# A change to a kernel

A Trainium2 kernel in raw Bass. Each change is traced through the code before it is run; then its result is given, and at the end why.

## The inputs

From the reference program:

~~~python
kernel_name = 'mk_vit_tower_postln_d1_tok_img256_r4_55465c'
~~~

The reference program's inputs, by name, type and shape:

~~~text
x: float32 [4, 1, 1024, 64]
L0_tok_d_gamma_batched: float32 [1024, 1024]
L0_tok_Wq: float32 [64, 64]
L0_tok_bq: float32 [64]
L0_tok_Wk: float32 [64, 64]
L0_tok_bk: float32 [64]
L0_tok_Wv: float32 [64, 64]
L0_tok_bv: float32 [64]
L0_tok_Wo: float32 [64, 64]
L0_tok_bo: float32 [64]
L0_tok_prelu_a: float32 []
L0_attn_W_in: float32 [64, 256]
L0_attn_b_in: float32 [256]
L0_attn_W_conv: float32 [128, 128]
L0_attn_b_conv: float32 [128]
L0_attn_A_log: float32 [128, 16]
L0_attn_W_bc: float32 [128, 32]
L0_attn_b_bc: float32 [32]
L0_attn_W_dt: float32 [128, 128]
L0_attn_b_dt: float32 [128]
L0_attn_W_out: float32 [128, 64]
L0_attn_b_out: float32 [64]
L0_ffn_route_id: int32 [64]
L0_ffn_Wi: float32 [128, 64]
L0_ffn_bi: float32 [128]
L0_ffn_Wr: float32 [2, 16, 128, 128]
L0_ffn_br: float32 [2, 16, 128]
L0_ffn_Ws: float32 [2, 1, 128, 128]
L0_ffn_bs: float32 [2, 1, 128]
L0_ffn_Wo: float32 [64, 128]
L0_ffn_bo: float32 [64]
~~~

## The kernel

This version passes the check below. Parts that the changes do not touch are left out, as marked.

~~~python
from contextlib import ExitStack
import concourse.bass as bass
from concourse import mybir
F32 = mybir.dt.float32
BF16 = mybir.dt.bfloat16
I32 = mybir.dt.int32
ALU = mybir.AluOpType
ACT = mybir.ActivationFunctionType
AX = mybir.AxisListType
P = 128
IMAGES = 4
T = 1024
D = 64
INNER = 128
STATES = 16
HID = 128
EXPERTS = 16
LAYERS = 2
HALF = T // 2
TILES = T // P
GROUPS = 64
GROUPS_IMG = GROUPS // IMAGES
GROUP = T // GROUPS_IMG
STEPS = STATES
EPS = 1e-5
USE_Q, USE_S, USE_CONV, USE_GATE, USE_BC, USE_DT = 0, 2, 18, 20, 22, 24
WORK_USES = 26
SCORES = []
# ... lines 29 to 31 left out
USE_YT, USE_OUT1, USE_X1, USE_H1, USE_F0, USE_L1, USE_L2, USE_OUT2 = 0, 2, 3, 4, 5, 7, 9, 11
TAIL_USES = 12
TAIL_SETUP = 2
EARLY, LATE = 0, 1
TAIL_AT = {
    (2, LATE): USE_YT, (3, LATE): USE_YT + 1, (4, LATE): USE_OUT1, (5, LATE): USE_X1, (9, LATE): USE_H1,
    (11, LATE): USE_F0, (12, LATE): USE_F0 + 1, (13, LATE): USE_L1, (14, LATE): USE_L1 + 1,
    (15, LATE): USE_L2, (16, LATE): USE_L2 + 1, (17, LATE): USE_OUT2,
}
LN_AT = (6, 18)
LAST_STEPS = LN_AT[1] + 4
PACK = [
    ("wqb", P), ("wkb", P), ("wvb", P), ("wo_tok", D), ("w_main_t", 2 * D), ("w_conv", INNER), ("b_main", 1),
    ("b_conv", 1), ("bo_tok", 1), ("prelu_a", 1), ("a_log", STATES),
    ("ident", P), ("w_gate", 2 * INNER), ("b_gate", 1), ("w_bc", 4 * 2 * STATES), ("b_bc", 1),
# ... lines 47 to 49 left out
PACK_AT = {}
PACK_COLS = 0
# ... lines 52 to 54 left out
PACK_FIRST = PACK_AT["ident"][0]
def vit_layer(nc, xT, gammaT, packed, routed_w, route, out):
    with ExitStack() as ctx:
        def sb(name, shape, dt=F32):
            return ctx.enter_context(nc.sbuf_tensor(name, shape, dt))
        def ps(name, shape):
            return ctx.enter_context(nc.psum_tensor(name, shape, F32))
        def sem(name):
            return ctx.enter_context(nc.semaphore(name))
# ... lines 64 to 66 left out
        group_w = sb("group_w", [P, GROUPS_IMG, LAYERS, HID])
# ... lines 68 to 81 left out
        qT = sb("qT", [P, T])
# ... lines 83 to 86 left out
        hT = sb("hT", [P, 2, HALF])
        bc = mixed[:, 0, :]
        xc = mixed[:, 1, :]
        gate = sb("gate", [P, 2, T])
        bc3 = sb("bc3", [P, 2, T], BF16)
# ... lines 92 to 98 left out
        y_t = sb("y_t", [P, T])
        h1T = y_t[:, 0:HALF]
        ln_x = sb("ln_x", [P, HALF])
        ln_q = sb("ln_q", [P, HALF])
        h1 = sb("h1", [P, HALF])
        h1b = sb("h1b", [P, HALF])
        f = sb("f", [P, T])
        yg = f
# ... lines 107 to 109 left out
        work = ps("work", [P, T])
        acc_r = ps("acc_r", [P, HALF])
        tail = ps("tail", [P, HALF])
        c_dram = nc.dram_tensor("c_dram", (IMAGES, STATES, T), F32, kind="Internal").ap()
        def const(name, rows=P, row0=0):
            at, cols = PACK_AT[name]
            return pack[row0:row0 + rows, at:at + cols]
        ident = const("ident")
# ... lines 118 to 127 left out
        s_wvo = sem("folded_weights_ready")
# ... lines 129 to 134 left out
        s_cw = sem("combined_weights_ready")
        s_gw = [sem(f"group_weights_loaded_{g}") for g in range(2)]
        work_full = sem("work_full")
        work_read = sem("work_read")
        tail_full = sem("tail_full")
        tail_read = sem("tail_read")
        v_full = sem("v_full")
        v_ready = sem("v_ready")
        gv_done = sem("mixed_used")
        prelu_part = sem("prelu_parts")
        h_ready = sem("h_ready")
        bc_hi = sem("bc_high_ready")
        bc_rest = sem("bc_rest_ready")
        bc_mid = sem("bc_middle_ready")
# ... lines 149 to 164 left out
        ln_cent = sem("ln_centred")
# ... lines 166 to 173 left out
        PHASES = range(-1, IMAGES + 2)
        def last_steps(p, n):
            return [(b, m) for b, m in ((p - 2, n + STEPS), (p - 1, n)) if 0 <= b < IMAGES and m < LAST_STEPS]
        def step_of(p, n):
            head = p + 1 if p + 1 < IMAGES else None
            scan = p if 0 <= p < IMAGES else None
            return head, scan, last_steps(p, n), STEPS * p + n
        def work_use(image, use):
            return WORK_USES * image + use
        def tail_use(image, use):
            return TAIL_SETUP + TAIL_USES * image + use
        def tail_to_read(n, half_step):
            return TAIL_AT.get((n, EARLY) if half_step == LATE else (n - 1, LATE))
        def bcast(ap, shape):
            return ap.unsqueeze(2).broadcast_to(shape)
        block = ctx.enter_context(nc.Block())
        @block.sync
        def _(sp):
# ... lines 192 to 196 left out
            def load_c(k):
                b, n = k // STEPS, k % STEPS
                if n == 0:
                    sp.wait_ge(c_stored, 16 * (b + 1))
                if k >= 4:
                    sp.wait_ge(hc_ready, k - 3)
                sp.dma_start(c_row[:, k % 4, :], c_dram[b, n, :].partition_broadcast(P)).then_inc(c_loaded[k % 4], 16)
            def load_group(b, g):
                if b >= 1:
                    sp.wait_ge(tail_full, tail_use(b - 1, USE_L2 + g // 8) + 1)
                e = sp.value_load(route_x[0:1, GROUPS_IMG * b + g:GROUPS_IMG * b + g + 1],
                                  min_val=0, max_val=EXPERTS)
                sp.dma_start(group_w[:, g, :, :].unsqueeze(2), expert_w[:, :, bass.ds(e, 1), :])\
                    .then_inc(s_gw[g // 8], 16)
            for p in PHASES:
                for n in range(STEPS):
# ... lines 213 to 222 left out
                    for b, m in last:
# ... lines 224 to 229 left out
                        if m == LN_AT[1] + 3:
                            sp.wait_ge(ln_out, 2 * b + 2)
                            for i in range(2):
                                sp.dma_start(out[b, i * HALF:(i + 1) * HALF, :].rearrange("(c t) d -> t c d", t=P),
                                             res[:, :].rearrange("p (c i d) -> p i c d", d=D, i=2)[:, i, :, :])\
                                    .then_inc(stored, 16)
            sp.wait_ge(stored, 32 * IMAGES)
        @block.tensor
        def _(pe):
            pe.wait_ge(s_pack, 16)
            nc.tensor.matmul(tail[:, 0:D], const("wvb", D), const("wo_tok", D), start=True, stop=True)
            nc.tensor.matmul(tail[:, D:D + P], const("wqb", D), const("wkb", D), start=True, stop=True)
            nc.tensor.matmul(tail[:, 192:192 + INNER], const("w_main_t"), const("w_conv"), start=True, stop=True)
            nc.tensor.matmul(tail[:, 320:321], const("w_conv"), const("b_main"), start=True, stop=True)\
                .then_inc(tail_full, 1)
            def begin_work(image, use):
                if work_use(image, use) >= 2:
                    pe.wait_ge(work_read, work_use(image, use) - 1)
            def begin_tail(image, use):
                pe.wait_ge(tail_read, tail_use(image, use))
            def project(image, use, weights, moving):
                for i in range(2):
                    begin_work(image, use + i)
                    nc.tensor.matmul(work[:, i * HALF:(i + 1) * HALF], weights, moving[:, i * HALF:(i + 1) * HALF],
                                     start=True, stop=True).then_inc(work_full, 1)
            def states_in(k):
                b, n = k // STEPS, k % STEPS
                if n == 0:
                    pe.wait_ge(bc_split, b + 1)
                    if b == 0:
                        pe.wait_ge(s_sel, 1)
                if k:
                    pe.wait_ge(ub_ready, k)
                for i in range(2):
                    mm = nc.tensor.matmul(b_row[:, i * HALF:(i + 1) * HALF], sel[:, n, :],
                                          bc3[:, b % 2, i * HALF:(i + 1) * HALF], start=True, stop=True)
                mm.then_inc(b_ready, 1)
            def states_out(k):
                b, n = k // STEPS, k % STEPS
                pe.wait_ge(hc_ready, k + 1)
                if n == 0 and b:
                    pe.wait_ge(y_read, b)
                for c in range(TILES):
                    mm = nc.tensor.matmul(acc_y[:, c * P:(c + 1) * P], hc[:, k % 2, c * P:(c + 1) * P], ident,
                                          start=(n == 0 and c % 4 == 0), stop=(n == STATES - 1), is_transpose=True,
                                          skip_group_check=True)
                mm.then_inc(hc_used, 1)
            def queries(b):
                pe.wait_ge(s_x, 16 * (b + 1))
                if b == 0:
                    pe.wait_ge(s_ones, 2)
                    pe.wait_ge(s_wvo, 5)
                project(b, USE_Q, wqk[:, :], x_in)
            def values(b):
                if b:
                    pe.wait_ge(prelu_part, 2 * b)
                for c in range(TILES):
                    mm = nc.tensor.matmul(acc_r[:, c * D:(c + 1) * D], x_in[:, c * P:(c + 1) * P],
                                          wvo[:, :], start=True, stop=True)
                mm.then_inc(v_full, 1)
            def head_part(b, n):
                for unit in SCORES[n - 1] if n else ():
                    j = unit // 2
                    if unit % 2 == 0:
                        continue
                    pe.wait_ge(work_read, work_use(b, USE_S + unit) + 1)
                    if j == 0:
                        pe.wait_ge(v_ready, b + 1)
                    for i in range(2):
                        mm = nc.tensor.matmul(acc_r[D * i:D * i + D, :], v_sb[:, j, :],
                                              mixed[:, j % 2, i * HALF:(i + 1) * HALF],
                                              start=(j == 0), stop=(j == TILES - 1), skip_group_check=True)
                    mm.then_inc(gv_done, 1)
            def scores(b, n):
                for unit in SCORES[n + 1] if n + 1 < STEPS else ():
                    j, i = unit // 2, unit % 2
                    begin_work(b, USE_S + unit)
                    if unit == 0:
                        pe.wait_ge(work_read, work_use(b, USE_S))
                    nc.tensor.matmul(work[:, i * HALF:(i + 1) * HALF], x_in[:, j * P:(j + 1) * P],
                                     qT[:, i * HALF:(i + 1) * HALF], start=True, stop=True).then_inc(work_full, 1)
                if n == 10:
                    gate_product(b)
                if n == 11:
                    pe.wait_ge(work_read, work_use(b, USE_CONV) + 2)
                    project(b, USE_BC, const("w_bc"), xc)
            def from_h(b, use, weights):
                for i in range(2):
                    begin_work(b, use + i)
                    nc.tensor.matmul(work[:, i * HALF:(i + 1) * HALF], weights(i), hT[:, b % 2, :],
                                     start=True, stop=True).then_inc(work_full, 1)
            def gate_product(b):
                if b == 0:
                    pe.wait_ge(s_pack2, 16)
                from_h(b, USE_GATE, lambda i: const("w_gate")[:, i * INNER:(i + 1) * INNER])
            def head_early(b, n):
                if n == 10:
                    pe.wait_ge(h_ready, b + 1)
                    from_h(b, USE_CONV, lambda i: w_mc[:, i, :])
                if n == 12:
                    project(b, USE_DT, const("w_dt"), xc)
            def last_part(b, n, half_step):
                use = TAIL_AT.get((n, half_step))
                if use is None:
                    return
                begin_tail(b, use)
                if use in (USE_YT, USE_YT + 1):
                    i = use - USE_YT
                    pe.wait_ge(y_read, b + 1)
                    for c in range(4 * i, 4 * i + 4):
                        mm = nc.tensor.transpose(tail[:, (c % 4) * P:(c % 4 + 1) * P], y_t[:, c * P:(c + 1) * P], ident)
                elif use == USE_OUT1:
                    pe.wait_ge(tail_read, tail_use(b, USE_YT) + 2)
                    for i in range(2):
                        mm = nc.tensor.matmul(tail[D * i:D * i + D, :], const("w_out"), yg[:, i * HALF:(i + 1) * HALF],
                                              start=True, stop=True, skip_group_check=True)
                elif use == USE_X1:
                    pe.wait_ge(tail_read, tail_use(b, USE_OUT1) + 1)
                    for c in range(TILES // 2):
                        mm = nc.tensor.transpose(tail[:, c * P:(c + 1) * P], yg[:, c * P:(c + 1) * P], ident)
                elif use == USE_H1:
                    pe.wait_ge(ln_out, 2 * b + 1)
                    for c in range(TILES // 2):
                        mm = nc.tensor.transpose(tail[:, c * P:(c + 1) * P], h1[:, c * P:(c + 1) * P], ident)
                elif use in (USE_F0, USE_F0 + 1):
                    i = use - USE_F0
                    mm = nc.tensor.matmul(tail[:, :], const("w_i", D, D * i), h1T[D * i:D * i + D, :],
                                          start=True, stop=True)
                elif use in (USE_L1, USE_L1 + 1, USE_L2, USE_L2 + 1):
                    layer, i = (use - USE_L1) // 2, (use - USE_L1) % 2
                    if layer == 0:
                        pe.wait_ge(s_gw[i], 16 * 8 * (b + 1))
                    for g in range(8 * i, 8 * i + 8):
                        mm = nc.tensor.matmul(tail[:, (g % 8) * GROUP:(g % 8 + 1) * GROUP], group_w[:, g, layer, :],
                                              f[:, g * GROUP:(g + 1) * GROUP], start=True, stop=True)
                elif use == USE_OUT2:
                    for c in range(TILES):
                        at = (2 * (c % 4) + c // 4) * D
                        mm = nc.tensor.matmul(tail[:, at:at + D], f[:, c * P:(c + 1) * P], const("w_o"),
                                              start=True, stop=True)
                mm.then_inc(tail_full, 1)
            queries(0)
            values(0)
            for p in PHASES:
                for n in range(STEPS):
                    head, scan, last, k = step_of(p, n)
                    if 0 <= k + 1 < STEPS * IMAGES:
# ... lines 377 to 393 left out
                    if p == -1 and n == 13:
                        pe.wait_ge(s_rt, 2)
                        pe.wait_ge(tail_read, 1)
                        for layer in range(LAYERS):
                            mm = nc.tensor.matmul(tail[:, layer * GROUPS:(layer + 1) * GROUPS],
                                                  const("b_r", EXPERTS)[:, layer * HID:(layer + 1) * HID],
                                                  onehot[:, :], start=True, stop=True)
                        mm.then_inc(tail_full, 1)
        @block.scalar
        def _(act):
# ... lines 404 to 407 left out
            act.wait_ge(s_pack, 16)
            nc.scalar.activation(neg_a[:, :], const("a_log"), ACT.Exp).then_inc(s_ea, 1)
            def decay_of(k):
                b, n = k // STEPS, k % STEPS
                if n == 0:
                    act.wait_ge(delta_ready, b + 1)
                    if b == 0:
                        act.wait_ge(s_na, 1)
                if k >= 2:
                    act.wait_ge(scan_done, k - 1)
                nc.scalar.activation(decay[:, k % 2, :], delta[:, b % 2, :], ACT.Exp, scale=neg_a[:, n:n + 1])\
                    .then_inc(decay_ready, 1)
            def halves(b, use, dst, func, **kw):
                for i in range(2):
                    act.wait_ge(work_full, work_use(b, use + i) + 1)
                    nc.scalar.activation(dst[:, i * HALF:(i + 1) * HALF], work[:, i * HALF:(i + 1) * HALF], func, **kw)\
                        .then_inc(work_read, 1)
            def gates(b):
                if b >= 2:
                    act.wait_ge(tail_read, tail_use(b - 2, USE_YT + 1) + 1)
                halves(b, USE_GATE, gate[:, b % 2, :], ACT.Silu, bias=const("b_gate"))
                act.preload_act_table_set("natural_log_exp_and_others")
            def queries(b):
                if b:
                    act.wait_ge(bc_split, b)
                halves(b, USE_Q, qT, ACT.Copy)
            def head_part(b, n):
                if n == 0:
                    act.wait_ge(v_full, b + 1)
                    nc.scalar.activation(v_sb[:, :, :], acc_r[:, :].rearrange("p (c d) -> p c d", d=D), ACT.Copy)\
                        .then_inc(v_ready, 1)
                if n == 10:
                    if b == 0:
                        act.wait_ge(s_wvo, 5)
                        act.wait_ge(s_pack2, 16)
                    halves(b, USE_CONV, xc, ACT.Silu, bias=b_mc[:, :])
                if n == 12:
                    act.wait_ge(work_read, work_use(b, USE_BC) + 2)
                    if b >= 2:
                        act.wait_ge(b_ready, STEPS * (b - 1))
                    nc.scalar.activation(bc3[:, b % 2, :], bc, ACT.Copy).then_inc(bc_hi, 1)
                if n == 13:
                    act.wait_ge(bc_rest, b + 1)
                    nc.scalar.activation(bc3[D:P, b % 2, :], qT[D:P, :], ACT.Copy).then_inc(bc_mid, 1)
                    if b >= 2:
                        act.wait_ge(decay_ready, STEPS * (b - 1))
                    for i in range(2):
                        act.wait_ge(sp_pos_ready, 2 * b + i + 1)
                        at = slice(i * HALF, (i + 1) * HALF)
                        nc.scalar.activation(delta[:, b % 2, at], work[:, at], ACT.Abs, bias=const("b_dt"))\
                            .then_inc(work_read, 1)
                    act.wait_ge(work_read, work_use(b, USE_DT) + 2)
                    nc.scalar.activation(delta[:, b % 2, :], delta[:, b % 2, :], ACT.Exp, scale=-1.0).then_inc(sp_step, 1)
            def last_part(b, n, half_step):
                if (n, half_step) == (1, LATE):
                    act.wait_ge(hc_used, STEPS * (b + 1))
                    nc.scalar.activation(y_t[:, :], acc_y[:, :], ACT.Copy).then_inc(y_read, 1)
                if half_step == LATE and n in LN_AT:
                    if n == LN_AT[0]:
                        act.wait_ge(tail_read, tail_use(b, USE_X1) + 1)
                    else:
                        act.wait_ge(ln_cent, b + 1)
                    if b:
                        act.wait_ge(stored, 32 * b)
                    nc.scalar.activation(ln_q[:, :], ln_x[:, :], ACT.Square).then_inc(ln_sq, 1)
                if half_step == EARLY and n - 2 in LN_AT:
                    count = 2 * b + LN_AT.index(n - 2)
                    act.wait_ge(ln_std, count + 1)
                    nc.scalar.activation(ln_s[:, 3, :], ln_s[:, 2, :], ACT.Ln).then_inc(ln_log, 1)
                    act.wait_ge(ln_log, 2 * count + 1)
                    nc.scalar.activation(ln_s[:, 3, :], ln_s[:, 3, :], ACT.Exp, scale=-0.5).then_inc(ln_log, 1)
                use = tail_to_read(n, half_step)
                if use == USE_H1:
                    act.wait_ge(tail_full, tail_use(b, use) + 1)
                    nc.scalar.activation(h1T, tail[:, :], ACT.Copy).then_inc(tail_read, 1)
                if use in (USE_F0, USE_F0 + 1):
                    i = use - USE_F0
                    act.wait_ge(tail_full, tail_use(b, use) + 1)
                    nc.scalar.activation(f[:, i * HALF:(i + 1) * HALF], tail[:, :], ACT.Relu, bias=const("b_i"))\
                        .then_inc(tail_read, 1)
                if use in (USE_L2, USE_L2 + 1):
                    layer, i = 1, use - USE_L2
                    act.wait_ge(tail_full, tail_use(b, use) + 1)
                    for g in range(8 * i, 8 * i + 8):
                        op = nc.scalar.activation(f[:, g * GROUP:(g + 1) * GROUP],
                                                  tail[:, (g % 8) * GROUP:(g % 8 + 1) * GROUP], ACT.Relu,
                                                  bias=group_b[:, layer, GROUPS_IMG * b + g:GROUPS_IMG * b + g + 1])
                    op.then_inc(tail_read, 1)
            queries(0)
            for p in PHASES:
                for n in range(STEPS):
                    head, scan, last, k = step_of(p, n)
                    if head is not None and n == 11:
                        gates(head)
                    if 0 <= k + 1 < STEPS * IMAGES:
                        decay_of(k + 1)
                    if head is not None and n == 14:
                        b = head
                        act.wait_ge(sp_step, 2 * b + 1)
                        nc.scalar.activation(delta[:, b % 2, :], delta[:, b % 2, :], ACT.Ln, bias=1.0).then_inc(sp_step, 1)
                        act.wait_ge(bc_rest2, head + 1)
                        nc.scalar.activation(bc3[96:P, head % 2, :], qT[96:P, :], ACT.Copy).then_inc(bc_split, 1)
                    for b, m in last:
                        last_part(b, m, EARLY)
# ... lines 512 to 518 left out
        def _(pool):
# ... lines 520 to 525 left out
            def combine_weights():
                pool.wait_ge(s_pack2, 16)
                for layer in range(LAYERS):
                    at = PACK_AT["w_s"][0] + layer * HID
                    nc.gpsimd.tensor_tensor(expert_w[:, layer, EXPERTS, :], pack[:, at:at + HID], ident, ALU.add)\
                        .then_inc(s_ws, 1)
                pool.wait_ge(s_ws, 2)
                pool.wait_ge(s_rw, 16)
                for layer in range(LAYERS):
                    w = expert_w[:, layer, 0:EXPERTS, :]
                    nc.gpsimd.tensor_tensor(w, w, expert_w[:, layer, EXPERTS, :].unsqueeze(1)
                                            .broadcast_to([P, EXPERTS, HID]), ALU.add).then_inc(s_cw, 1)
                pool.wait_ge(s_cw, 2)
                pool.sem_inc(s_cw, 1)
            def weigh(k):
                pool.wait_ge(scan_done, k + 1)
                pool.wait_ge(c_loaded[k % 4], 16 * (k // 4 + 1))
                if k >= 2:
                    pool.wait_ge(hc_used, k - 1)
                nc.gpsimd.tensor_tensor(hc[:, k % 2, :], h[:, k % 3, :], c_row[:, k % 4, :], ALU.mult)\
                    .then_inc(hc_ready, 1)
            def head_part(b, n):
                if n == 12:
                    pool.wait_ge(bc_hi, b + 1)
                    nc.gpsimd.tensor_tensor(qT[:, :], bc, bc3[:, b % 2, :], ALU.subtract).then_inc(bc_rest, 1)
                if n == 13:
                    pool.wait_ge(bc_mid, b + 1)
                    nc.gpsimd.tensor_tensor(qT[:, :], qT[:, :], bc3[:, b % 2, :], ALU.subtract).then_inc(bc_rest2, 1)
            def last_part(b, n):
                if n == 10:
                    pool.wait_ge(ln_out, 2 * b + 1)
                    if b:
                        pool.wait_ge(tail_read, tail_use(b - 1, USE_OUT2) + 1)
                    nc.gpsimd.tensor_tensor(h1b[:, :].rearrange("p (c d) -> p c d", d=D),
                                            h1[:, :].rearrange("p (c d) -> p c d", d=D),
                                            const("b_o").unsqueeze(1).broadcast_to([P, TILES, D]), ALU.add)\
                        .then_inc(h1b_ready, 1)
            for p in PHASES:
                for n in range(STEPS):
# ... lines 565 to 574 left out
        def _(dve):
# ... lines 576 to 578 left out
            nc.vector.memset(x_in[D:D + 1, :], 1.0).then_inc(s_ones, 1)
            dve.wait_ge(tail_full, 1)
            dve.wait_ge(s_pack, 16)
            nc.vector.tensor_copy(wqk[:, :], tail[:, D:D + P]).then_inc(s_wvo, 1)
            nc.vector.tensor_copy(wvo[:, :], tail[:, 0:D]).then_inc(s_wvo, 1)
            dve.wait_ge(s_mc0, 1)
            for i in range(2):
# ... lines 586 to 610 left out
            def group_bias():
                dve.wait_ge(tail_full, 2)
                for layer in range(LAYERS):
                    at = PACK_AT["b_s"][0] + layer
                    op = nc.vector.tensor_scalar(group_b[:, layer, :], tail[:, layer * GROUPS:(layer + 1) * GROUPS],
                                                 pack[:, at:at + 1], None, ALU.add)
                op.then_inc(tail_read, 1)
            def drive(k):
                b, n = k // STEPS, k % STEPS
                if n == 0:
                    dve.wait_ge(u_ready, b + 1)
                dve.wait_ge(b_ready, k + 1)
                if k >= 2:
                    dve.wait_ge(scan_done, k - 1)
                nc.vector.tensor_tensor(ub[:, k % 2, :], u[:, b % 2, :], b_row[:, :], ALU.mult).then_inc(ub_ready, 1)
            def scan_step(k):
                dve.wait_ge(ub_ready, k + 1)
                dve.wait_ge(decay_ready, k + 1)
                if k >= 3:
                    dve.wait_ge(hc_ready, k - 2)
                nc.vector.tensor_tensor_scan(h[:, k % 3, :], decay[:, k % 2, :], ub[:, k % 2, :], 0.0,
                                             ALU.mult, ALU.add).then_inc(scan_done, 1)
            def head_part(b, n):
                for unit in SCORES[n]:
# ... lines 635 to 639 left out
                    if b and unit == 0:
                        dve.wait_ge(bc_rest, b)
                        dve.wait_ge(c_stored, 16 * b)
                    if b and unit == 2:
# ... lines 644 to 646 left out
                    nc.vector.tensor_tensor(mixed[:, j % 2, at], gam[:, j, at], work[:, at], ALU.mult)\
                        .then_inc(work_read, 1)
            def prelu(b):
                dve.wait_ge(gv_done, TILES * (b + 1))
                for i, op in enumerate((ALU.min, ALU.max)):
                    nc.vector.tensor_scalar(pre[:, i, :], acc_r[:, :], const("bo_tok"), 0.0, ALU.add, op)\
                        .then_inc(prelu_part, 1)
                dve.wait_ge(prelu_part, 2 * b + 2)
                if b >= 2:
                    dve.wait_ge(tail_read, tail_use(b - 2, USE_OUT1) + 1)
                nc.vector.scalar_tensor_tensor(out=hT[:, b % 2, :], in0=pre[:, 0, :], scalar=const("prelu_a"),
                                               in1=pre[:, 1, :], op0=ALU.mult, op1=ALU.add).then_inc(h_ready, 1)
            def states(b):
                for i in range(2):
                    dve.wait_ge(work_full, work_use(b, USE_BC + i) + 1)
                    dve.wait_ge(work_read, work_use(b, USE_BC + i))
                    at = slice(i * HALF, (i + 1) * HALF)
                    nc.vector.tensor_scalar(bc[:, at], work[:, at], const("b_bc"), None, ALU.add).then_inc(work_read, 1)
            def step_sizes(b):
                if b:
                    dve.wait_ge(delta_ready, b)
                for i in range(2):
                    dve.wait_ge(work_full, work_use(b, USE_DT + i) + 1)
                    at = slice(i * HALF, (i + 1) * HALF)
                    nc.vector.tensor_scalar(sp_pos[:, at], work[:, at], const("b_dt"), 0.0, ALU.add, ALU.max)\
                        .then_inc(sp_pos_ready, 1)
            def rows(ap):
                return ap.rearrange("p (c d) -> p c d", d=D)
            def norm(count, part, dst, src=None):
                x3 = rows(ln_x[:, :])
                if part == 0:
                    nc.vector.tensor_reduce(ln_s[:, 0, :], src, AX.X, ALU.add).then_inc(ln_sum, 1)
                    dve.wait_ge(ln_sum, count + 1)
                    nc.vector.scalar_tensor_tensor(out=x3, in0=bcast(ln_s[:, 0, :], [P, TILES, D]), scalar=-1.0 / D,
                                                   in1=src, op0=ALU.mult, op1=ALU.add)\
                        .then_inc(tail_read if count % 2 == 0 else ln_cent, 1)
                if part == 1:
                    dve.wait_ge(ln_sq, count + 1)
                    nc.vector.tensor_reduce(ln_s[:, 1, :], rows(ln_q[:, :]), AX.X, ALU.add).then_inc(ln_var, 1)
                    dve.wait_ge(ln_var, count + 1)
                    nc.vector.tensor_scalar(ln_s[:, 2, :], ln_s[:, 1, :], 1.0 / D, EPS, ALU.mult, ALU.add)\
                        .then_inc(ln_std, 1)
                if part == 2:
                    v, r, t = ln_s[:, 2, :], ln_s[:, 3, :], ln_s[:, 4, :]
                    dve.wait_ge(ln_log, 2 * count + 2)
                    nc.vector.tensor_tensor(t, r, r, ALU.mult).then_inc(ln_pow, 1)
                    dve.wait_ge(ln_pow, 3 * count + 1)
                    nc.vector.scalar_tensor_tensor(out=t, in0=t, scalar=-0.5, in1=v, op0=ALU.mult, op1=ALU.mult)\
                        .then_inc(ln_pow, 1)
                    dve.wait_ge(ln_pow, 3 * count + 2)
                    nc.vector.scalar_tensor_tensor(out=r, in0=t, scalar=1.5, in1=r, op0=ALU.add, op1=ALU.mult)\
                        .then_inc(ln_pow, 1)
                    dve.wait_ge(ln_pow, 3 * count + 3)
                    nc.vector.tensor_tensor(dst, x3, bcast(ln_s[:, 3, :], [P, TILES, D]), ALU.mult).then_inc(ln_out, 1)
            def last_part(b, n, half_step):
                use = tail_to_read(n, half_step)
                if use in (USE_YT, USE_YT + 1):
                    at = slice((use - USE_YT) * HALF, (use - USE_YT + 1) * HALF)
                    dve.wait_ge(tail_full, tail_use(b, use) + 1)
                    dve.wait_ge(work_read, work_use(b, USE_GATE) + 2)
                    nc.vector.tensor_tensor(yg[:, at], gate[:, b % 2, at], tail[:, :], ALU.mult).then_inc(tail_read, 1)
                if use == USE_OUT1:
                    dve.wait_ge(tail_full, tail_use(b, use) + 1)
                    nc.vector.scalar_tensor_tensor(out=yg[:, 0:HALF], in0=tail[:, :], scalar=const("b_out"),
                                                   in1=hT[:, b % 2, :], op0=ALU.add, op1=ALU.add).then_inc(tail_read, 1)
                if use == USE_X1:
                    dve.wait_ge(tail_full, tail_use(b, use) + 1)
                    norm(2 * b, 0, None, rows(tail[:, :]))
                if use in (USE_L1, USE_L1 + 1):
                    i = use - USE_L1
                    dve.wait_ge(tail_full, tail_use(b, use) + 1)
                    for g in range(8 * i, 8 * i + 8):
                        at = GROUPS_IMG * b + g
                        op = nc.vector.tensor_scalar(f[:, g * GROUP:(g + 1) * GROUP],
                                                     tail[:, (g % 8) * GROUP:(g % 8 + 1) * GROUP],
                                                     group_b[:, 0, at:at + 1], 0.0, ALU.add, ALU.max)
                    op.then_inc(tail_read, 1)
                if use == USE_OUT2:
                    dve.wait_ge(tail_full, tail_use(b, use) + 1)
                    dve.wait_ge(h1b_ready, b + 1)
                    nc.vector.tensor_tensor(ln_x[:, :], tail[:, :], h1b[:, :], ALU.add).then_inc(tail_read, 1)
                    dve.wait_ge(tail_read, tail_use(b, use) + 1)
                    norm(2 * b + 1, 0, None, rows(ln_x[:, :]))
                if (n, half_step) == (LN_AT[0] + 1, LATE):
                    norm(2 * b, 1, None)
                if (n, half_step) == (LN_AT[0] + 3, EARLY):
                    if b:
                        dve.wait_ge(h1b_ready, b)
                    norm(2 * b, 2, rows(h1[:, :]))
                if (n, half_step) == (LN_AT[1] + 1, LATE):
                    norm(2 * b + 1, 1, None)
                if (n, half_step) == (LN_AT[1] + 3, EARLY):
                    norm(2 * b + 1, 2, rows(res[:, :]))
# ... lines 740 to 770 left out
def kernel(**inputs):
# ... lines 772 to 779 left out
    def place(name, value, row0=0, col0=0):
        at = PACK_AT[name][0] + col0
        packed[row0:row0 + value.shape[0], at:at + value.shape[1]] = value
# ... lines 783 to 809 left out
    for layer in range(LAYERS):
# ... lines 811 to 822 left out
    args = [nc.dram_tensor(name, v.shape, mybir.dt.from_np(v.dtype), kind="ExternalInput").ap()
            for name, v in arrays.items()]
    out = nc.dram_tensor("out", (IMAGES, T, D), F32, kind="ExternalOutput").ap()
# ... lines 826 to 829 left out
~~~

## The check

Each version is built for the chip and then run in the instruction-level simulator with its race detector on. The run must end, and the outputs must be finite and agree with the reference within bounds. A version can fail by a data race, a semaphore race, a deadlock, NaN or inf, wrong values, a read of memory that it has not written, or a refusal by the build. The simulator fills memory that was never written with NaN and refuses most reads of bytes that still belong to an earlier tile.

## Change 1, to the kernel above

~~~diff
--- before.py
+++ after.py
@@ -37,6 +37,11 @@
     (2, LATE): USE_YT, (3, LATE): USE_YT + 1, (4, LATE): USE_OUT1, (5, LATE): USE_X1, (9, LATE): USE_H1,
     (11, LATE): USE_F0, (12, LATE): USE_F0 + 1, (13, LATE): USE_L1, (14, LATE): USE_L1 + 1,
     (15, LATE): USE_L2, (16, LATE): USE_L2 + 1, (17, LATE): USE_OUT2,
+}
+TAIL_FROM = {
+    USE_OUT1: (USE_YT, USE_YT + 1), USE_X1: (USE_OUT1,), USE_F0: (USE_H1,), USE_F0 + 1: (USE_H1,),
+    USE_L1: (USE_F0,), USE_L1 + 1: (USE_F0 + 1,), USE_L2: (USE_L1,), USE_L2 + 1: (USE_L1 + 1,),
+    USE_OUT2: (USE_L2, USE_L2 + 1),
 }
 LN_AT = (6, 18)
 LAST_STEPS = LN_AT[1] + 4
@@ -138,6 +143,8 @@
         work_read = sem("work_read")
         tail_full = sem("tail_full")
         tail_read = sem("tail_read")
+        side_full = sem("side_full")
+        side_read = sem("side_read")
         v_full = sem("v_full")
         v_ready = sem("v_ready")
         gv_done = sem("mixed_used")
@@ -182,6 +189,18 @@
             return WORK_USES * image + use
         def tail_use(image, use):
             return TAIL_SETUP + TAIL_USES * image + use
+        def tail_at(image, use):
+            if image < IMAGES - 1:
+                return tail[:, :], tail_full, tail_read, tail_use(image, use)
+            if use % 2 == 0:
+                return tail[:, :], tail_full, tail_read, tail_use(image, use // 2)
+            return work[:, 0:HALF], side_full, side_read, use // 2
+        def tail_filled(image, use):
+            _, full, _, before = tail_at(image, use)
+            return full, before + 1
+        def tail_taken(image, use):
+            _, _, read, before = tail_at(image, use)
+            return read, before + 1
         def tail_to_read(n, half_step):
             return TAIL_AT.get((n, EARLY) if half_step == LATE else (n - 1, LATE))
         def bcast(ap, shape):
@@ -246,7 +265,14 @@
                 if work_use(image, use) >= 2:
                     pe.wait_ge(work_read, work_use(image, use) - 1)
             def begin_tail(image, use):
-                pe.wait_ge(tail_read, tail_use(image, use))
+                _, _, read, before = tail_at(image, use)
+                if before:
+                    pe.wait_ge(read, before)
+                else:
+                    pe.wait_ge(work_read, WORK_USES * IMAGES)
+                if image == IMAGES - 1:
+                    for source in TAIL_FROM.get(use, ()):
+                        pe.wait_ge(*tail_taken(image, source))
             def project(image, use, weights, moving):
                 for i in range(2):
                     begin_work(image, use + i)
@@ -278,10 +304,12 @@
                 pe.wait_ge(s_x, 16 * (b + 1))
                 if b == 0:
                     pe.wait_ge(s_ones, 2)
-                    pe.wait_ge(s_wvo, 5)
+                    pe.wait_ge(s_wvo, 1)
                 project(b, USE_Q, wqk[:, :], x_in)
             def values(b):
-                if b:
+                if b == 0:
+                    pe.wait_ge(s_wvo, 2)
+                else:
                     pe.wait_ge(prelu_part, 2 * b)
                 for c in range(TILES):
                     mm = nc.tensor.matmul(acc_r[:, c * D:(c + 1) * D], x_in[:, c * P:(c + 1) * P],
@@ -325,6 +353,8 @@
             def head_early(b, n):
                 if n == 10:
                     pe.wait_ge(h_ready, b + 1)
+                    if b == 0:
+                        pe.wait_ge(s_wvo, 4)
                     from_h(b, USE_CONV, lambda i: w_mc[:, i, :])
                 if n == 12:
                     project(b, USE_DT, const("w_dt"), xc)
@@ -333,41 +363,40 @@
                 if use is None:
                     return
                 begin_tail(b, use)
+                bank = tail_at(b, use)[0]
                 if use in (USE_YT, USE_YT + 1):
                     i = use - USE_YT
                     pe.wait_ge(y_read, b + 1)
                     for c in range(4 * i, 4 * i + 4):
-                        mm = nc.tensor.transpose(tail[:, (c % 4) * P:(c % 4 + 1) * P], y_t[:, c * P:(c + 1) * P], ident)
+                        mm = nc.tensor.transpose(bank[:, (c % 4) * P:(c % 4 + 1) * P], y_t[:, c * P:(c + 1) * P], ident)
                 elif use == USE_OUT1:
-                    pe.wait_ge(tail_read, tail_use(b, USE_YT) + 2)
                     for i in range(2):
-                        mm = nc.tensor.matmul(tail[D * i:D * i + D, :], const("w_out"), yg[:, i * HALF:(i + 1) * HALF],
+                        mm = nc.tensor.matmul(bank[D * i:D * i + D, :], const("w_out"), yg[:, i * HALF:(i + 1) * HALF],
                                               start=True, stop=True, skip_group_check=True)
                 elif use == USE_X1:
-                    pe.wait_ge(tail_read, tail_use(b, USE_OUT1) + 1)
                     for c in range(TILES // 2):
-                        mm = nc.tensor.transpose(tail[:, c * P:(c + 1) * P], yg[:, c * P:(c + 1) * P], ident)
+                        mm = nc.tensor.transpose(bank[:, c * P:(c + 1) * P], yg[:, c * P:(c + 1) * P], ident)
                 elif use == USE_H1:
                     pe.wait_ge(ln_out, 2 * b + 1)
                     for c in range(TILES // 2):
-                        mm = nc.tensor.transpose(tail[:, c * P:(c + 1) * P], h1[:, c * P:(c + 1) * P], ident)
+                        mm = nc.tensor.transpose(bank[:, c * P:(c + 1) * P], h1[:, c * P:(c + 1) * P], ident)
                 elif use in (USE_F0, USE_F0 + 1):
                     i = use - USE_F0
-                    mm = nc.tensor.matmul(tail[:, :], const("w_i", D, D * i), h1T[D * i:D * i + D, :],
+                    mm = nc.tensor.matmul(bank[:, :], const("w_i", D, D * i), h1T[D * i:D * i + D, :],
                                           start=True, stop=True)
                 elif use in (USE_L1, USE_L1 + 1, USE_L2, USE_L2 + 1):
                     layer, i = (use - USE_L1) // 2, (use - USE_L1) % 2
                     if layer == 0:
                         pe.wait_ge(s_gw[i], 16 * 8 * (b + 1))
                     for g in range(8 * i, 8 * i + 8):
-                        mm = nc.tensor.matmul(tail[:, (g % 8) * GROUP:(g % 8 + 1) * GROUP], group_w[:, g, layer, :],
+                        mm = nc.tensor.matmul(bank[:, (g % 8) * GROUP:(g % 8 + 1) * GROUP], group_w[:, g, layer, :],
                                               f[:, g * GROUP:(g + 1) * GROUP], start=True, stop=True)
                 elif use == USE_OUT2:
                     for c in range(TILES):
                         at = (2 * (c % 4) + c // 4) * D
-                        mm = nc.tensor.matmul(tail[:, at:at + D], f[:, c * P:(c + 1) * P], const("w_o"),
+                        mm = nc.tensor.matmul(bank[:, at:at + D], f[:, c * P:(c + 1) * P], const("w_o"),
                                               start=True, stop=True)
-                mm.then_inc(tail_full, 1)
+                mm.then_inc(tail_filled(b, use)[0], 1)
             queries(0)
             values(0)
             for p in PHASES:
@@ -424,7 +453,7 @@
                         .then_inc(work_read, 1)
             def gates(b):
                 if b >= 2:
-                    act.wait_ge(tail_read, tail_use(b - 2, USE_YT + 1) + 1)
+                    act.wait_ge(*tail_taken(b - 2, USE_YT + 1))
                 halves(b, USE_GATE, gate[:, b % 2, :], ACT.Silu, bias=const("b_gate"))
                 act.preload_act_table_set("natural_log_exp_and_others")
             def queries(b):
@@ -436,6 +465,8 @@
                     act.wait_ge(v_full, b + 1)
                     nc.scalar.activation(v_sb[:, :, :], acc_r[:, :].rearrange("p (c d) -> p c d", d=D), ACT.Copy)\
                         .then_inc(v_ready, 1)
+                if n == 9:
+                    act.preload_act_table_set("silu_and_others")
                 if n == 10:
                     if b == 0:
                         act.wait_ge(s_wvo, 5)
@@ -447,8 +478,6 @@
                         act.wait_ge(b_ready, STEPS * (b - 1))
                     nc.scalar.activation(bc3[:, b % 2, :], bc, ACT.Copy).then_inc(bc_hi, 1)
                 if n == 13:
-                    act.wait_ge(bc_rest, b + 1)
-                    nc.scalar.activation(bc3[D:P, b % 2, :], qT[D:P, :], ACT.Copy).then_inc(bc_mid, 1)
                     if b >= 2:
                         act.wait_ge(decay_ready, STEPS * (b - 1))
                     for i in range(2):
@@ -456,6 +485,8 @@
                         at = slice(i * HALF, (i + 1) * HALF)
                         nc.scalar.activation(delta[:, b % 2, at], work[:, at], ACT.Abs, bias=const("b_dt"))\
                             .then_inc(work_read, 1)
+                    act.wait_ge(bc_rest, b + 1)
+                    nc.scalar.activation(bc3[D:P, b % 2, :], qT[D:P, :], ACT.Copy).then_inc(bc_mid, 1)
                     act.wait_ge(work_read, work_use(b, USE_DT) + 2)
                     nc.scalar.activation(delta[:, b % 2, :], delta[:, b % 2, :], ACT.Exp, scale=-1.0).then_inc(sp_step, 1)
             def last_part(b, n, half_step):
@@ -464,7 +495,7 @@
                     nc.scalar.activation(y_t[:, :], acc_y[:, :], ACT.Copy).then_inc(y_read, 1)
                 if half_step == LATE and n in LN_AT:
                     if n == LN_AT[0]:
-                        act.wait_ge(tail_read, tail_use(b, USE_X1) + 1)
+                        act.wait_ge(*tail_taken(b, USE_X1))
                     else:
                         act.wait_ge(ln_cent, b + 1)
                     if b:
@@ -477,22 +508,23 @@
                     act.wait_ge(ln_log, 2 * count + 1)
                     nc.scalar.activation(ln_s[:, 3, :], ln_s[:, 3, :], ACT.Exp, scale=-0.5).then_inc(ln_log, 1)
                 use = tail_to_read(n, half_step)
+                bank = None if use is None else tail_at(b, use)[0]
                 if use == USE_H1:
-                    act.wait_ge(tail_full, tail_use(b, use) + 1)
-                    nc.scalar.activation(h1T, tail[:, :], ACT.Copy).then_inc(tail_read, 1)
+                    act.wait_ge(*tail_filled(b, use))
+                    nc.scalar.activation(h1T, bank[:, :], ACT.Copy).then_inc(tail_taken(b, use)[0], 1)
                 if use in (USE_F0, USE_F0 + 1):
                     i = use - USE_F0
-                    act.wait_ge(tail_full, tail_use(b, use) + 1)
-                    nc.scalar.activation(f[:, i * HALF:(i + 1) * HALF], tail[:, :], ACT.Relu, bias=const("b_i"))\
-                        .then_inc(tail_read, 1)
+                    act.wait_ge(*tail_filled(b, use))
+                    nc.scalar.activation(f[:, i * HALF:(i + 1) * HALF], bank[:, :], ACT.Relu, bias=const("b_i"))\
+                        .then_inc(tail_taken(b, use)[0], 1)
                 if use in (USE_L2, USE_L2 + 1):
                     layer, i = 1, use - USE_L2
-                    act.wait_ge(tail_full, tail_use(b, use) + 1)
+                    act.wait_ge(*tail_filled(b, use))
                     for g in range(8 * i, 8 * i + 8):
                         op = nc.scalar.activation(f[:, g * GROUP:(g + 1) * GROUP],
-                                                  tail[:, (g % 8) * GROUP:(g % 8 + 1) * GROUP], ACT.Relu,
+                                                  bank[:, (g % 8) * GROUP:(g % 8 + 1) * GROUP], ACT.Relu,
                                                   bias=group_b[:, layer, GROUPS_IMG * b + g:GROUPS_IMG * b + g + 1])
-                    op.then_inc(tail_read, 1)
+                    op.then_inc(tail_taken(b, use)[0], 1)
             queries(0)
             for p in PHASES:
                 for n in range(STEPS):
@@ -555,7 +587,7 @@
                 if n == 10:
                     pool.wait_ge(ln_out, 2 * b + 1)
                     if b:
-                        pool.wait_ge(tail_read, tail_use(b - 1, USE_OUT2) + 1)
+                        pool.wait_ge(*tail_taken(b - 1, USE_OUT2))
                     nc.gpsimd.tensor_tensor(h1b[:, :].rearrange("p (c d) -> p c d", d=D),
                                             h1[:, :].rearrange("p (c d) -> p c d", d=D),
                                             const("b_o").unsqueeze(1).broadcast_to([P, TILES, D]), ALU.add)\
@@ -653,7 +685,7 @@
                         .then_inc(prelu_part, 1)
                 dve.wait_ge(prelu_part, 2 * b + 2)
                 if b >= 2:
-                    dve.wait_ge(tail_read, tail_use(b - 2, USE_OUT1) + 1)
+                    dve.wait_ge(*tail_taken(b - 2, USE_OUT1))
                 nc.vector.scalar_tensor_tensor(out=hT[:, b % 2, :], in0=pre[:, 0, :], scalar=const("prelu_a"),
                                                in1=pre[:, 1, :], op0=ALU.mult, op1=ALU.add).then_inc(h_ready, 1)
             def states(b):
@@ -679,7 +711,7 @@
                     dve.wait_ge(ln_sum, count + 1)
                     nc.vector.scalar_tensor_tensor(out=x3, in0=bcast(ln_s[:, 0, :], [P, TILES, D]), scalar=-1.0 / D,
                                                    in1=src, op0=ALU.mult, op1=ALU.add)\
-                        .then_inc(tail_read if count % 2 == 0 else ln_cent, 1)
+                        .then_inc(tail_taken(count // 2, USE_X1)[0] if count % 2 == 0 else ln_cent, 1)
                 if part == 1:
                     dve.wait_ge(ln_sq, count + 1)
                     nc.vector.tensor_reduce(ln_s[:, 1, :], rows(ln_q[:, :]), AX.X, ALU.add).then_inc(ln_var, 1)
@@ -700,32 +732,33 @@
                     nc.vector.tensor_tensor(dst, x3, bcast(ln_s[:, 3, :], [P, TILES, D]), ALU.mult).then_inc(ln_out, 1)
             def last_part(b, n, half_step):
                 use = tail_to_read(n, half_step)
+                bank = None if use is None else tail_at(b, use)[0]
                 if use in (USE_YT, USE_YT + 1):
                     at = slice((use - USE_YT) * HALF, (use - USE_YT + 1) * HALF)
-                    dve.wait_ge(tail_full, tail_use(b, use) + 1)
+                    dve.wait_ge(*tail_filled(b, use))
                     dve.wait_ge(work_read, work_use(b, USE_GATE) + 2)
-                    nc.vector.tensor_tensor(yg[:, at], gate[:, b % 2, at], tail[:, :], ALU.mult).then_inc(tail_read, 1)
+                    nc.vector.tensor_tensor(yg[:, at], gate[:, b % 2, at], bank[:, :], ALU.mult).then_inc(tail_taken(b, use)[0], 1)
                 if use == USE_OUT1:
-                    dve.wait_ge(tail_full, tail_use(b, use) + 1)
-                    nc.vector.scalar_tensor_tensor(out=yg[:, 0:HALF], in0=tail[:, :], scalar=const("b_out"),
-                                                   in1=hT[:, b % 2, :], op0=ALU.add, op1=ALU.add).then_inc(tail_read, 1)
+                    dve.wait_ge(*tail_filled(b, use))
+                    nc.vector.scalar_tensor_tensor(out=yg[:, 0:HALF], in0=bank[:, :], scalar=const("b_out"),
+                                                   in1=hT[:, b % 2, :], op0=ALU.add, op1=ALU.add).then_inc(tail_taken(b, use)[0], 1)
                 if use == USE_X1:
-                    dve.wait_ge(tail_full, tail_use(b, use) + 1)
-                    norm(2 * b, 0, None, rows(tail[:, :]))
+                    dve.wait_ge(*tail_filled(b, use))
+                    norm(2 * b, 0, None, rows(bank[:, :]))
                 if use in (USE_L1, USE_L1 + 1):
                     i = use - USE_L1
-                    dve.wait_ge(tail_full, tail_use(b, use) + 1)
+                    dve.wait_ge(*tail_filled(b, use))
                     for g in range(8 * i, 8 * i + 8):
                         at = GROUPS_IMG * b + g
                         op = nc.vector.tensor_scalar(f[:, g * GROUP:(g + 1) * GROUP],
-                                                     tail[:, (g % 8) * GROUP:(g % 8 + 1) * GROUP],
+                                                     bank[:, (g % 8) * GROUP:(g % 8 + 1) * GROUP],
                                                      group_b[:, 0, at:at + 1], 0.0, ALU.add, ALU.max)
-                    op.then_inc(tail_read, 1)
+                    op.then_inc(tail_taken(b, use)[0], 1)
                 if use == USE_OUT2:
-                    dve.wait_ge(tail_full, tail_use(b, use) + 1)
+                    dve.wait_ge(*tail_filled(b, use))
                     dve.wait_ge(h1b_ready, b + 1)
-                    nc.vector.tensor_tensor(ln_x[:, :], tail[:, :], h1b[:, :], ALU.add).then_inc(tail_read, 1)
-                    dve.wait_ge(tail_read, tail_use(b, use) + 1)
+                    nc.vector.tensor_tensor(ln_x[:, :], bank[:, :], h1b[:, :], ALU.add).then_inc(tail_taken(b, use)[0], 1)
+                    dve.wait_ge(*tail_taken(b, use))
                     norm(2 * b + 1, 0, None, rows(ln_x[:, :]))
                 if (n, half_step) == (LN_AT[0] + 1, LATE):
                     norm(2 * b, 1, None)
~~~

### Trace

1. Hunks in order:
   - `TAIL_FROM` table is added.
   - Semaphores `side_full` and `side_read` are added.
   - `tail_at`, `tail_filled` and `tail_taken` send image 3's odd uses to `work[:, 0:HALF]`.
   - `begin_tail` is rewritten.
   - Setup waits become `s_wvo` 1 in `queries`, 2 in `values`, and 4 at n == 10.
   - PE `last_part` writes `bank`, and two explicit waits go.
   - ACT `gates` and the Square wait use `tail_taken`.
   - `silu_and_others` is preloaded at n == 9.
   - At n == 13 the Abs pair moves ahead of the `bc_mid` copy.
   - ACT, Pool and DVE tail readers use the new pairs, and the increment in `norm` is selected by image.

2. Counters. For images 0 to 2, `tail_at` returns the old bank, semaphores and count. Image 0, use 0 has before = 2; image 2, use 11 has before = 2+24+11 = 37. For image 3, even uses 0,2,4,6,8,10 give before = 38..43 on `tail`. Odd uses 1,3,5,7,9,11 give 0..5 on `work`. Program order on PE is 0..11, so each semaphore is filled in rising order: the ends are `tail_full` 44 and `side_full` 6. PE matmuls complete in program order, so each count names one fill.

3. Can different increments meet one read wait? Readers alternate between DVE and ACT. On `tail` they are DVE, DVE, ACT, ACT, DVE, ACT. Each fill waits for `before` reads of its own semaphore, and its reader waits for that fill, so the increments form one chain. On the side they are DVE, DVE, ACT, DVE, ACT, DVE, chained likewise. `norm(2*b, 0)` increments `tail_taken(3, USE_X1)[0]`, which is `side_read`, since 6 // 2 = 3; it makes 2, the value that ACT's Square awaits.

4. Is `work` free when use 1 writes it? before = 0 takes the branch `pe.wait_ge(work_read, WORK_USES * IMAGES)`, that is 104. The uses are 2+16+2+2+2+2 = 26 per image, and all 104 reads are needed. DVE's extra read in `step_sizes` precedes the ACT Abs through `sp_pos_ready`. Image 3's head runs at p = 2 and use 1 at p = 4, n = 3, so no later head product exists. The half is 512 fp32, exactly one bank, so a read of `tail` beside a write of `work` meets different banks.

5. Data dependences of image 3, once carried by the single counter:
   - OUT1 waits `tail_read` 39 and `side_read` 1, so both halves of `yg` are there.
   - X1 waits `side_read` 1 and `tail_read` 40, the OUT1 result.
   - H1 waits `tail_read` 40 and `ln_out` 7.
   - F0 waits `side_read` 2 and `tail_read` 41; F0+1 waits `tail_read` 41. `h1T` is written.
   - L1 waits `side_read` 3 (F0 taken); L1+1 waits `tail_read` 42 (F0+1 taken).
   - L2 waits `side_read` 4; L2+1 waits `tail_read` 43.
   - OUT2 waits `side_read` 5 and `tail_read` 44, so all of `f` is final.

6. Overwrites. `h1T` aliases `y_t[:, 0:HALF]`; ACT writes it after `tail_full` 41, and both YT transposes precede that on PE. ACT F0 overwrites `f[:, 0:HALF]` after `side_full` 3, behind the X1 transposes. F0+1 overwrites the upper half after `tail_full` 42, behind the OUT1 matmul that read it. L1 and L2 reads of `f` precede their own fill counts, and halves are disjoint (8 groups of 64). DVE's YT+1 write of upper `f` follows `side_full` 1, which lies behind image 2's OUT2 matmuls at p = 4, n = 1. Each is closed by PE completion order.

7. Cross-image waits. `gates` and `prelu` use b-2, at most 1; Pool's `h1b` uses b-1, at most 2; `load_group` uses b-1, at most 2. All keep old counts. ACT `ln_q` and DVE `ln_x` reuse keep `ln_sq`, `ln_cent` and DVE order. Hidden sync lines 224–229 might hold a tail count; no printed line shows one.

8. Setup: is `s_wvo` 1 enough for `wqk`? The first increment is the `wqk` copy, the second `wvo`, both DVE, which is strict FIFO. `queries` reads only `wqk` and `x_in`, with `s_ones` and `s_x` kept; `values(0)` waits 2. At n == 10 `from_h` reads `w_mc` and waits 4. The loop of two after `s_mc0` suggests increments 3 and 4, with `b_mc` fifth, but those lines are left out. ACT still waits 5 for `b_mc`.

9. Does the routing product at n == 13 lose protection of `tail`? It keeps `tail_read` 1. Also PE's USE_BC at n == 11 waits for CONV reads, which ACT makes after `s_wvo` 5. So all five conversions are over.

10. The preload at n == 9: in p ≥ 0, `decay_of` at n = 10 runs Exp afterwards. Would it use Silu's set? The Trainium skill's ScalarE activation LUT page says that a back-end pass puts a load before every activation needing one, while a missing function would give garbage. The conv Silu had no visible preload before, consistent with automatic loads. The set name's validity is not shown in printed code; this is a remaining risk, with no line against it.

11. The n == 13 move. Could `sp_pos_ready` depend on `bc_mid`? DVE `step_sizes` needs `work_full` for DT and `delta_ready` b. PE's DT project needs BC reads by DVE and `xc`. None names `bc_mid`. Through the scan: Pool may block in `head_part(13)` awaiting `bc_mid`, with weigh of earlier steps done, at least 16p+12. A DVE scan of 16p+14 needs `hc_ready` 16p+12, already reached, and ACT has issued decay 16p+14. So DVE can reach the step sizes. The exact DVE order is left out.

12. Does the move break buffers? Abs writes `delta[:, b % 2]` after the retained `decay_ready` wait. The copy reads `qT` after `bc_rest` and writes `bc3[D:P]`; Pool's second subtract still waits `bc_mid`, the last copy `bc_rest2`, and next `queries` `bc_split`. Exp still waits DT reads.

13. Operands: PE writes PSUM in fp32, ACT and DVE read one PSUM tensor input each, and `bank` is None only where no use reads it. Two more semaphores are a small addition.

14. Weighing: no fault follows from the printed lines. The riskiest access is PE's first write of `work[:, 0:HALF]` at use 1, closed by the wait on `work_read` 104; the second is OUT2's read of `f`, closed by `TAIL_FROM[USE_OUT2]`. Left-out setup order and the table-set name hold the residual doubt. The forecast is a pass.

Verdict before the run: it passes the check (chance of passing: 84 in 100).

### Result

The version passed the check.

## Why change 1 passed

A near version failed with a data race:

~~~text
PsumBankConflict: PSUM bank conflict (core 0): DVE READ(tail) and the earlier PE WRITE(tail) both use PSUM bank 7, partitions 0-31, and nothing orders them: the earlier instruction is PE instruction #1034 and engine DVE is only synchronized with PE instructions through #1030.
Prior Instruction I-2681 :  PE Matmult out=[dt.float32@tail_set+384:[[512, 128], [1, 128]]] in=[dt.float32@pack_set+724:[[2204, 128], [1, 128]], dt.float32@y_t_set+896:[[1024, 128], [1, 128]]] start_tensor_calc=True stop_tensor_calc=True is_transpose=True tile_size=(128, 128) tile_position=(0, 0)  update:S[tail_full]++1
[cut]
~~~

From that version to this one (the hunks that bear on the fault; 3 others are left out):

~~~diff
--- before.py
+++ after.py
@@ -369,19 +369,19 @@
                     pe.wait_ge(y_read, b + 1)
                     for c in range(4 * i, 4 * i + 4):
-                        mm = nc.tensor.transpose(tail[:, (c % 4) * P:(c % 4 + 1) * P], y_t[:, c * P:(c + 1) * P], ident)
+                        mm = nc.tensor.transpose(bank[:, (c % 4) * P:(c % 4 + 1) * P], y_t[:, c * P:(c + 1) * P], ident)
                 elif use == USE_OUT1:
                     for i in range(2):
-                        mm = nc.tensor.matmul(tail[D * i:D * i + D, :], const("w_out"), yg[:, i * HALF:(i + 1) * HALF],
+                        mm = nc.tensor.matmul(bank[D * i:D * i + D, :], const("w_out"), yg[:, i * HALF:(i + 1) * HALF],
                                               start=True, stop=True, skip_group_check=True)
                 elif use == USE_X1:
                     for c in range(TILES // 2):
-                        mm = nc.tensor.transpose(tail[:, c * P:(c + 1) * P], yg[:, c * P:(c + 1) * P], ident)
+                        mm = nc.tensor.transpose(bank[:, c * P:(c + 1) * P], yg[:, c * P:(c + 1) * P], ident)
                 elif use == USE_H1:
                     pe.wait_ge(ln_out, 2 * b + 1)
                     for c in range(TILES // 2):
-                        mm = nc.tensor.transpose(tail[:, c * P:(c + 1) * P], h1[:, c * P:(c + 1) * P], ident)
+                        mm = nc.tensor.transpose(bank[:, c * P:(c + 1) * P], h1[:, c * P:(c + 1) * P], ident)
                 elif use in (USE_F0, USE_F0 + 1):
                     i = use - USE_F0
-                    mm = nc.tensor.matmul(tail[:, :], const("w_i", D, D * i), h1T[D * i:D * i + D, :],
+                    mm = nc.tensor.matmul(bank[:, :], const("w_i", D, D * i), h1T[D * i:D * i + D, :],
                                           start=True, stop=True)
                 elif use in (USE_L1, USE_L1 + 1, USE_L2, USE_L2 + 1):
@@ -390,12 +390,12 @@
                         pe.wait_ge(s_gw[i], 16 * 8 * (b + 1))
                     for g in range(8 * i, 8 * i + 8):
-                        mm = nc.tensor.matmul(tail[:, (g % 8) * GROUP:(g % 8 + 1) * GROUP], group_w[:, g, layer, :],
+                        mm = nc.tensor.matmul(bank[:, (g % 8) * GROUP:(g % 8 + 1) * GROUP], group_w[:, g, layer, :],
                                               f[:, g * GROUP:(g + 1) * GROUP], start=True, stop=True)
                 elif use == USE_OUT2:
                     for c in range(TILES):
                         at = (2 * (c % 4) + c // 4) * D
-                        mm = nc.tensor.matmul(tail[:, at:at + D], f[:, c * P:(c + 1) * P], const("w_o"),
+                        mm = nc.tensor.matmul(bank[:, at:at + D], f[:, c * P:(c + 1) * P], const("w_o"),
                                               start=True, stop=True)
-                mm.then_inc(tail_full, 1)
+                mm.then_inc(tail_filled(b, use)[0], 1)
             queries(0)
             values(0)
@@ -738,12 +738,12 @@
                     dve.wait_ge(*tail_filled(b, use))
                     dve.wait_ge(work_read, work_use(b, USE_GATE) + 2)
-                    nc.vector.tensor_tensor(yg[:, at], gate[:, b % 2, at], tail[:, :], ALU.mult).then_inc(tail_read, 1)
+                    nc.vector.tensor_tensor(yg[:, at], gate[:, b % 2, at], bank[:, :], ALU.mult).then_inc(tail_taken(b, use)[0], 1)
                 if use == USE_OUT1:
                     dve.wait_ge(*tail_filled(b, use))
-                    nc.vector.scalar_tensor_tensor(out=yg[:, 0:HALF], in0=tail[:, :], scalar=const("b_out"),
-                                                   in1=hT[:, b % 2, :], op0=ALU.add, op1=ALU.add).then_inc(tail_read, 1)
+                    nc.vector.scalar_tensor_tensor(out=yg[:, 0:HALF], in0=bank[:, :], scalar=const("b_out"),
+                                                   in1=hT[:, b % 2, :], op0=ALU.add, op1=ALU.add).then_inc(tail_taken(b, use)[0], 1)
                 if use == USE_X1:
                     dve.wait_ge(*tail_filled(b, use))
-                    norm(2 * b, 0, None, rows(tail[:, :]))
+                    norm(2 * b, 0, None, rows(bank[:, :]))
                 if use in (USE_L1, USE_L1 + 1):
                     i = use - USE_L1
~~~

The risky place is image 3's `USE_YT + 1`. Its `tail_at` count is 0, so `begin_tail` waits `work_read` 104 (4 × 26), not DVE's read of `tail` for use 0. That is sound only because PE then writes `bank`, here `work[:, 0:HALF]`: all image products are read by then, and no later one follows.

The near version kept the split waits, but its lines wrote `tail[:, (c % 4) * P:(c % 4 + 1) * P]` and incremented `tail_full`. The message fits: the PE write at `tail_set+384` from `y_t_set+896` is c = 7, the last transpose of `USE_YT + 1`. DVE is synchronised only through #1030; four transposes later is #1034. So #1030 is likely c = 3, the last of use 0, and DVE's gate product reads `tail` for use 0 while c = 4..7 overwrite it. The image is likely 3, the only one split.

In this version `bank`, `tail_filled(b, use)[0]` and `tail_taken(b, use)[0]` all come from one `tail_at`, so bank and counters agree. The image's SBUF data that each use reads (`y_t`, `yg`, `h1`, `h1T`, `f`) is covered by `TAIL_FROM`, and for the `y_t` transposes and `USE_H1` by `y_read` and `ln_out`. The bank rule is from the PSUM page of the Trainium skill and the message: two engines must not use one bank and quadrant at once. The pairing of bank with counter is from the code.

The trace in hindsight. The forecast was right. Steps 3 and 4 decided it: separate read and fill chains per bank, and `work_read` 104 before the first write of `work`. Step 5 adds the data waits. Recounted: 38 to 43 and 0 to 5 before, ends 44 and 6, and 39/1 for OUT1 up to 44/5 for OUT2 all hold. Step 8's increments 3 to 5 and step 11's Pool and DVE order rest on left-out lines, and step 10's automatic loads rest on the page that it cites, not on printed code; step 7 also leaves SP lines open. The pass settles for the simulator that the `silu_and_others` preload is accepted, that the reordered n == 13 does not deadlock, and that the lowered `s_wvo` waits cause no reported fault. It settles nothing about the chip.

To carry over. When alternate uses of one PSUM bank are moved to a second bank with its own semaphores, check for every use that the writer, the reader, the wait and both increments select the same bank, and that SBUF dependences once carried by the single counter are waited for explicitly.
